# Graph layer: gated edge messages summed per destination node, then row normalisation

A Trainium2 kernel in raw Bass, and a series of changes to it. Each change is traced through the code, then its result is given.

The edges are cut into batches of seven 128-edge tiles and the batches into chunks, each with a 128-node window of `x`. The Pool queue gathers source rows: 22 held batches from `x` into `held_x`, then the remaining (ring) batches from `table` into the six-batch ring `gath`. For each batch the tensor queue spreads the window's projected rows over the edges (`own_side`), the vector queue subtracts the projected source rows, forms the logit and scales the source rows, the scalar queue applies the sigmoid, and `add_up` sums into `ps_sum`. At each chunk's end `take_sums` copies `ps_sum` out, `carry` feeds the sums into the next chunk, and `finish_rows` and `normalise` produce the output rows. Crossings between queues are ordered by counted semaphores, and a flag that `check_vector` derives from `judge`'s tests selects a general path after the window path.

## The inputs

The reference program's inputs, by name, type and shape:

~~~text
x: float32 [12500, 128]
src: int32 [412500]
dst: int32 [412500]
L0_gnn_W1: float32 [128, 128]
L0_gnn_b1: float32 [128]
L0_gnn_W2: float32 [128, 1]
L0_gnn_b2: float32 [1]
L0_gnn_W4: float32 [128, 128]
L0_gnn_b4: float32 [128]
~~~

## The kernel

This version passes the check below. Parts that the changes do not touch are left out, as marked.

~~~python
import concourse.bass as bass
from concourse import mybir
from contextlib import ExitStack
FP32 = mybir.dt.float32
BF16 = mybir.dt.bfloat16
I32 = mybir.dt.int32
ALU = mybir.AluOpType
ACT = mybir.ActivationFunctionType
AX = mybir.AxisListType
P = 128
F = 128
EPS = 1e-5
ROUND = 12582912.0
BT = 7
NB = 4
K = BT * NB
CHUNK = K * P
BATCH = BT * P
NEAR = 42
WK = 3 * NEAR
SW = F + 2
RB = 6
SLOTS = 4
DB = 2
HELD = 22
EARLY = 3
PAIRS = (BT + 1) // 2
STEPS = 4
GT = 4
COLS = 8
BANKS = 7
STAGES = 4
GU = 4
ZR = 10
class Sizes:
    def __init__(self, nodes, edges):
        self.nodes, self.edges = nodes, edges
        self.chunks = edges // CHUNK
        self.batches = self.chunks * NB
        left = edges - self.chunks * CHUNK
        assert 0 < left <= BATCH
        self.left = left
        self.full_tiles = edges // P
        self.last_rows = edges - self.full_tiles * P
        assert 0 < self.last_rows < P
        self.tiles = self.full_tiles + 1
        self.tail_tiles = self.tiles - self.chunks * K
        self.last_base = nodes - P
        self.gp = max(n for n in range(1, P) if edges % (n * GU) == 0 and nodes % (n * GU) == 0)
        self.edge_turns = edges // (self.gp * GU)
        self.node_tiles = nodes // self.gp
        self.tp = max(n for n in range(1, P + 1) if nodes % (n * GT) == 0)
        self.each = nodes // self.tp
        self.groups = self.each // GT
        self.held = [(h + 1) * self.batches // (HELD + 1) for h in range(HELD)]
        assert min(b - a for a, b in zip([0] + self.held, self.held)) > PAIRS * STEPS and self.groups > 16
class Chain:
    def __init__(self, eng, sem, before):
        self.eng, self.sem, self.count = eng, sem, before
    def __call__(self, ins):
        ins.then_inc(self.sem, 1)
        self.count = self.count + 1
        self.eng.wait_ge(self.sem, self.count)
def wait(eng, sem, value):
    if value > 0:
        eng.wait_ge(sem, value)
def build(nc, x, src, dst, W1, b1, W2, b2, W4, b4, x_cols, x_turned, src_tiles, dst_tiles, firsts, out):
    z = Sizes(x.shape[0], src.shape[0])
    with ExitStack() as ctx:
        def sb(name, shape, dt=FP32):
            return ctx.enter_context(nc.sbuf_tensor(name, shape, dt))
        def ps(name, shape, dt=FP32):
            return ctx.enter_context(nc.psum_tensor(name, shape, dt))
        def sem(name):
            return ctx.enter_context(nc.semaphore(name))
        def sems(name, n):
            return [sem(f"{name}{i}") for i in range(n)]
        acc = nc.dram_tensor("acc", (z.nodes + P, F + 1), FP32, kind="Internal").ap()
        table = nc.dram_tensor("table", (z.nodes, 2 * F), FP32, kind="Internal").ap()
        parts_of = nc.dram_tensor("parts_of", (SLOTS, 3 * P, F), BF16, kind="Internal").ap()
# ... lines 81 to 140 left out
        def in_arena(n):
            lo = taken[0]
            taken[0] = lo + n
            assert taken[0] <= RB * BT * 2 * F
            return arena[:, lo:lo + n]
        dst_at = in_arena(z.tiles).bitcast(I32)
        first_i = in_arena(z.batches + 1).bitcast(I32)
# ... lines 148 to 183 left out
        def ps_wgt(g):
            lo = (g % 2) * BT
            return ps_log[:, lo:lo + tiles_of(g)]
        const_in = sem("const_in")
        w_in = sem("w_in")
        iota_done = sem("iota_done")
        const_chain = sem("const_chain")
        const_done = sem("const_done")
        src_in = sems("src_in", EARLY + 1)
        dst_in = sem("dst_in")
        first_in = sem("first_in")
        base_chain = sem("base_chain")
        base_ready = sem("base_ready")
        rel_ready = sem("rel_ready")
        col_placed = sem("col_placed")
        group_in = sems("group_in", COLS)
        turned = sem("turned")
        turn_copied = sem("turn_copied")
        table_out = sems("table_out", STAGES)
        window_in = sems("window_in", 3)
        win_ready = sem("win_ready")
        own_ready = sem("own_ready")
        win_read = sem("win_read")
        high_ready = sem("high_ready")
        rest_ready = sem("rest_ready")
        mid_ready = sem("mid_ready")
        low_ready = sem("low_ready")
        parts_out = sems("parts_out", 2)
        parts_in = sems("parts_in", 2 * NB)
        rows_of_dst_in = sems("rows_of_dst_in", 2)
        held_in = sem("held_in")
        heldT_ready = sem("heldT_ready")
        heldT_copied = sem("heldT_copied")
        held_u_ready = sem("held_u_ready")
        held_u_copied = sem("held_u_copied")
        x_copied = sem("x_copied")
        gathered = sems("gathered", RB)
        away_ready = sem("away_ready")
        hot_ready = sem("hot_ready")
        z_ready = sem("z_ready")
        z_read = sem("z_read")
        relu_ready = sem("relu_ready")
        logit_ready = sem("logit_ready")
        wgt_ready = sem("wgt_ready")
        wgt_col_ready = sem("wgt_col_ready")
        hot_en_ready = sem("hot_en_ready")
        scaled = sem("scaled")
        summed = sem("summed")
        sums_out = sem("sums_out")
        carry_ready = sem("carry_ready")
        rows_chain = sem("rows_chain")
        rows_done = sem("rows_done")
        norm_chain = sem("norm_chain")
        y_ready = sem("y_ready")
        y_out = sems("y_out", 2)
        judge_chain = sem("judge_chain")
        judged = sem("judged")
        total_ready = sem("total_ready")
# ... lines 242 to 244 left out
        act_gate = sem("act_gate")
        pool_gate = sem("pool_gate")
        dve_gate = sem("dve_gate")
        g_clear = sem("g_clear")
        g_cleared = sem("g_cleared")
        g_tile = sem("g_tile")
        g_ids_in = sems("g_ids_in", GU)
        g_x_in = sems("g_x_in", GU)
        g_added = sems("g_added", GU)
        g_node_in = sems("g_node_in", GU)
        g_node_out = sems("g_node_out", GU)
        (g_theta_ready, g_thetaT_ready, g_thetaT_copied, g_hid_ready, g_relu_ready, g_logit_ready,
         g_wgt_ready, g_terms_ready, g_dst_ready, g_spread, g_same_ready, g_to_ready, g_sum_ready,
         g_rows_ready, g_xT_ready, g_xT_copied, g_lin_ready, g_y_ready, g_chain, gn_chain) = [
            sem(name) for name in (
                "g_theta_ready", "g_thetaT_ready", "g_thetaT_copied", "g_hid_ready", "g_relu_ready",
                "g_logit_ready", "g_wgt_ready", "g_terms_ready", "g_dst_ready", "g_spread",
                "g_same_ready", "g_to_ready", "g_sum_ready", "g_rows_ready", "g_xT_ready",
                "g_xT_copied", "g_lin_ready", "g_y_ready", "g_chain", "gn_chain")]
        last_chunk = z.chunks - 1
        all_batches = z.batches + 1
        first_tiles = RB * BT
        def chunk_of(g):
            return min(g // NB, last_chunk)
        def chunk_and_place(g):
            return chunk_of(g), g - chunk_of(g) * NB
        def end_of(c):
            return all_batches if c == last_chunk else (c + 1) * NB
        def tiles_of(g):
            return z.tail_tiles if g == z.batches else BT
        held_no = {g: h for h, g in enumerate(z.held)}
        ringed = [g for g in range(all_batches) if g not in held_no]
        place = {g: n for n, g in enumerate(ringed)}
        def slot_of(g):
            return (place[g] % RB) * BT
        def landed(g):
            return 16 * (BT * (place[g] // RB) + tiles_of(g))
        def held_step(g):
            for h, at in enumerate(z.held):
                n = g - (z.held[h - 1] + 1 if h else 0)
                if g < at:
                    return (h, n // STEPS, n % STEPS) if 0 <= n < PAIRS * STEPS else None
            return None
        def pair(q):
            return range(2 * q, min(BT, 2 * q + 2))
        def wait_for_table(eng):
            for s in range(STAGES):
                eng.wait_ge(table_out[s], 16 * len(range(s, z.groups, STAGES)))
            eng.wait_ge(x_copied, 16 * z.groups)
        def by_chunk(a, k):
            return a[:, 0:z.chunks * k].rearrange("p (c k) -> p c k", k=k)
        def by_batch(a):
            return a[:, 0:z.chunks * K].rearrange("p (c k) -> p c k", k=BT)
        def spread_over(a, n, k):
            return a[:, 0:n].rearrange("p (c a) -> p c a", a=1).to_broadcast([P, n, k])
        def place_bases(dve):
            v = nc.vector
            link = Chain(dve, base_chain, 0)
            dve.wait_ge(first_in, 16)
            n, c = z.batches, z.chunks
            link(v.tensor_scalar(base_i[:, :], by_chunk(first_i, NB)[:, :, 0], z.last_base, None, ALU.min))
            v.tensor_tensor(by_chunk(near_off, NB), by_chunk(first_i, NB), spread_over(base_i, c, NB), ALU.subtract)
            link(v.tensor_tensor(near_off[:, n:n + 1], first_i[:, n:n + 1], base_i[:, c - 1:c], ALU.subtract))
            link(v.tensor_scalar(near_off[:, :], near_off[:, :], 0.0, float(P - NEAR), ALU.max, ALU.min))
            link(v.tensor_scalar(near_row[:, :], near_off[:, :], 3.0, None, ALU.mult))
            v.tensor_copy(base_f[:, :], base_i[:, :]).then_inc(base_ready, 1)
            dve.wait_ge(base_ready, 1)
# ... lines 312 to 315 left out
        def place_rel(dve):
            v = nc.vector
            dve.wait_ge(dst_in, 16)
            lo = z.chunks * K
            v.tensor_tensor(by_chunk(rel, K), by_chunk(dst_at, K), spread_over(base_i, z.chunks, K), ALU.subtract)
            v.tensor_tensor(rel[:, lo:z.tiles], dst_at[:, lo:z.tiles],
                            base_i[:, last_chunk:z.chunks].to_broadcast([P, z.tiles - lo]), ALU.subtract)\
                .then_inc(rel_ready, 1)
            dve.wait_ge(rel_ready, 1)
        def in_table(a, k):
            return a.rearrange("(p i) f -> p i f", i=z.each)[:, k * GT:(k + 1) * GT, :]
        def load_group(sp, k):
            s = k % COLS
            sp.dma_start(group_cols[:, s, :, :], x_turned[:, k * GT:(k + 1) * GT, :]).then_inc(group_in[s], 16)
        def copy_x(sp, k):
            each = z.nodes // z.groups
            sp.dma_start(table[k * each:(k + 1) * each, F:2 * F], x[k * each:(k + 1) * each, :]).then_inc(x_copied, 16)
        def project_group(pe, k):
            s, bank = k % COLS, ps_group[k % BANKS]
            pe.wait_ge(group_in[s], 16 * (k // COLS + 1))
            wait(pe, turn_copied, k - BANKS + 1)
            for t in range(GT):
                last = nc.tensor.matmul(bank[0:z.tp, t, :], group_cols[:, s, t, :], w14[:, 0:F],
                                        start=True, stop=True)
            last.then_inc(turned, 1)
        def copy_group(act, k):
            s = k % STAGES
            act.wait_ge(turned, k + 1)
            wait(act, table_out[s], 16 * (k // STAGES))
            act.sem_inc(act_gate, 1)
            nc.scalar.copy(group_u[0:z.tp, s, :, :], ps_group[k % BANKS][0:z.tp, :, :]).then_inc(turn_copied, 1)
            act.wait_ge(turn_copied, k + 1)
            act.dma_start(in_table(table, k)[:, :, 0:F], group_u[0:z.tp, s, :, :]).then_inc(table_out[s], 16)
        def turn_held(pe, h, q):
            pe.wait_ge(held_in, 16 * BT * HELD)
            wait(pe, held_u_copied, h * PAIRS + q)
            for t, e in enumerate(pair(q)):
                last = nc.tensor.transpose(ps_hid[:, t * P:(t + 1) * P], held_x[:, h * BT + e, :], ident[:, :])
            last.then_inc(heldT_ready, 1)
        def copy_heldT(act, h, q):
            n = len(pair(q))
            act.wait_ge(heldT_ready, h * PAIRS + q + 1)
            wait(act, held_u_ready, h * PAIRS + q)
            nc.scalar.copy(held_xT[:, 0:n, :], ps_hid[:, 0:n * P].rearrange("p (t e) -> p t e", e=P))\
                .then_inc(heldT_copied, 1)
        def project_held(pe, h, q):
            pe.wait_ge(heldT_copied, h * PAIRS + q + 1)
            for t, e in enumerate(pair(q)):
                last = nc.tensor.matmul(ps_hid[:, (2 + t) * P:(3 + t) * P], held_xT[:, t, :], w14[:, 0:F],
                                        start=True, stop=True)
            last.then_inc(held_u_ready, 1)
        def copy_held(act, h, q):
            n = len(pair(q))
            act.wait_ge(held_u_ready, h * PAIRS + q + 1)
            if h:
                act.wait_ge(z_read, z.held[h - 1] + 1)
            nc.scalar.copy(held_u[:, 2 * q:2 * q + n, :],
                           ps_hid[:, 2 * P:(2 + n) * P].rearrange("p (t f) -> p t f", f=F)).then_inc(held_u_copied, 1)
        def load_parts(sp, g):
            buf = g % (2 * NB)
            row = sp.value_load(near_row[0:1, g:g + 1], min_val=0, max_val=3 * (P - NEAR))
            sp.dma_start(parts[0:WK, buf, :], parts_of[chunk_of(g) % SLOTS, bass.ds(row, WK), :])\
                .then_inc(parts_in[buf], 16)
        def store_parts(sp, c):
            sp.wait_ge(low_ready, c + 1)
            sp.sem_inc(sp_gate, 1)
            sp.dma_start(parts_of[c % SLOTS, :, :].rearrange("(p m) f -> p m f", m=3), stage[:, c % 2, :, :])\
                .then_inc(parts_out[c % 2], 16)
            sp.wait_ge(parts_out[c % 2], 16 * (c // 2 + 1))
            sp.sem_inc(sp_gate, 1)
            for g in range(c * NB, end_of(c)):
                load_parts(sp, g)
        def load_window(sp, c):
            base = sp.value_load(base_i[0:1, c:c + 1], min_val=0, max_val=z.last_base)
            sp.dma_start(winT[:, c % 2, :], x_cols[:, bass.ds(base, P)]).then_inc(window_in[c % 3], 16)
            sp.dma_start(window[:, c % 3, :], x[bass.ds(base, P), :]).then_inc(window_in[c % 3], 16)
        def store_result(sp, c):
            sp.wait_ge(y_ready, c + 1)
            if c:
                sp.wait_ge(y_out[(c - 1) % 2], 16 * ((c - 1) // 2 + 1))
            sp.sem_inc(sp_gate, 1)
            base = sp.value_load(base_i[0:1, c:c + 1], min_val=0, max_val=z.last_base)
            sp.dma_start(out[bass.ds(base, P), :], yout[:, c % 2, :]).then_inc(y_out[c % 2], 16)
        def load_src(sp, lo, hi, to):
            sp.dma_start(src_at[:, lo:hi], src_tiles[:, lo:hi]).then_inc(to, 16)
        def windows_sync(sp):
# ... lines 402 to 420 left out
            sp.wait_ge(base_ready, 1)
            sp.sem_inc(sp_gate, 1)
            load_window(sp, 0)
            for k in range(z.groups):
                copy_x(sp, k)
                if k + COLS < z.groups:
                    sp.wait_ge(turned, k + 1)
                    sp.sem_inc(sp_gate, 1)
                    load_group(sp, k + COLS)
            store_parts(sp, 0)
            for c in range(last_chunk + 1):
                if c < last_chunk:
                    wait(sp, rows_done, c - 1)
                    wait(sp, win_ready, c)
                    sp.sem_inc(sp_gate, 1)
                    load_window(sp, c + 1)
                    store_parts(sp, c + 1)
                if c:
                    store_result(sp, c - 1)
            store_result(sp, last_chunk)
            for q in range(2):
                sp.wait_ge(y_out[q], 16 * len(range(q, last_chunk + 1, 2)))
            sp.sem_inc(sp_gate, 1)
        def windows_gpsimd(pool):
            for h, g in enumerate(z.held):
                if h <= EARLY:
                    pool.wait_ge(src_in[h], 16 if h < EARLY else 16 * (EARLY + 1))
                    pool.sem_inc(pool_gate, 1)
                for t in range(BT):
                    ids = bass.IndirectOffsetOnAxis(ap=src_at[:, g * BT + t:g * BT + t + 1], axis=0)
                    nc.gpsimd.indirect_dma_start(held_x[:, h * BT + t, :], None, x, ids).then_inc(held_in, 16)
            wait_for_table(pool)
            pool.wait_ge(judged, 1)
            pool.sem_inc(pool_gate, 1)
            for n, g in enumerate(ringed):
                if n >= RB:
                    pool.wait_ge(scaled, ringed[n - RB] + 1)
                    pool.sem_inc(pool_gate, 1)
                if n >= 3:
                    pool.wait_ge(z_ready, ringed[n - 3] + 1)
                    pool.sem_inc(pool_gate, 1)
                for t in range(tiles_of(g)):
                    ids = bass.IndirectOffsetOnAxis(ap=src_at[:, g * BT + t:g * BT + t + 1], axis=0)
                    nc.gpsimd.indirect_dma_start(gath[:, slot_of(g) + t, :], None, table, ids)\
                        .then_inc(gathered[place[g] % RB], 16)
        def windows_tensor(pe):
            def own_side(g):
                b, buf = g % 2, g % (2 * NB)
                wait(pe, relu_ready, g - 1)
                pe.wait_ge(parts_in[buf], 16 * (g // (2 * NB) + 1))
                pe.wait_ge(hot_ready, g + 1)
                for t in range(tiles_of(g)):
                    last = nc.tensor.matmul(ps_z[b][:, t, :], hot_ne[0:WK, b, t * P:(t + 1) * P],
                                            parts[0:WK, buf, :], start=True, stop=True)
                last.then_inc(z_ready, 1)
            def carry(c):
                pe.wait_ge(carry_ready, c)
                pe.wait_ge(sums_out, c)
                nc.tensor.matmul(ps_sum[:, 0:SW], carry_sel[:, c % 2, :], sums[:, :], start=True, stop=False)
            def add_up(g):
                b = g % 2
                stop = g + 1 == end_of(chunk_of(g))
                pe.wait_ge(hot_en_ready, g + 1)
                pe.wait_ge(scaled, g + 1)
                pe.wait_ge(wgt_col_ready, g + 1)
                for t in range(tiles_of(g)):
                    last = nc.tensor.matmul(ps_sum[:, 0:SW], hot_en[:, b, t, :], scaled_x[:, b, t, :],
                                            start=(g == 0 and t == 0), stop=(stop and t == tiles_of(g) - 1))
                last.then_inc(summed, 1)
            def project_window(c):
                pe.wait_ge(window_in[c % 3], 32 * (c // 3 + 1))
                wait(pe, win_read, c)
                nc.tensor.matmul(ps_win[:, 0:2 * F], winT[:, c % 2, :], w14[:, :], start=True, stop=True)\
                    .then_inc(win_ready, 1)
            pe.wait_ge(w_in, 16 * 2)
            for k in range(z.groups):
                project_group(pe, k)
                if k == z.groups // 2:
                    pe.wait_ge(col_placed, 1)
                    project_window(0)
            pe.wait_ge(turn_copied, z.groups)
            check_tensor(pe)
            own_side(0)
            for g in range(all_batches):
                c, j = chunk_and_place(g)
                if g + 1 < all_batches:
                    own_side(g + 1)
                if j == 0 and c < last_chunk:
                    pe.wait_ge(hot_en_ready, g + 1)
                    project_window(c + 1)
                if j == 0 and c:
                    carry(c)
                add_up(g)
                if held_step(g):
                    h, q, step_no = held_step(g)
                    if step_no == 0:
                        turn_held(pe, h, q)
                    if step_no == 2:
                        project_held(pe, h, q)
        def windows_scalar(act):
            def load_dst_rows(p):
                lo, hi = p * DB * BATCH, min(z.edges, (p + 1) * DB * BATCH)
                nc.scalar.dma_start(dst_rows[0:WK, p % 2, 0:hi - lo],
                                    dst[lo:hi].rearrange("(a e) -> a e", a=1).to_broadcast([WK, hi - lo]))\
                    .then_inc(rows_of_dst_in[p % 2], 16)
            def distance(g):
                b, p, lo = g % 2, g // DB, g % DB * BATCH
                n = tiles_of(g) * P if g < z.batches else z.left
                wait(act, hot_ready, g - 1)
                act.wait_ge(rows_of_dst_in[p % 2], 16 * (p // 2 + 1))
                nc.scalar.activation(away[0:WK, b, 0:n], dst_rows[0:WK, p % 2, lo:lo + n], ACT.Abs,
                                     bias=neg_ids[0:WK, g:g + 1]).then_inc(away_ready, 1)
            def one_hot(g):
                b = g % 2
                n = tiles_of(g) * P if g < z.batches else z.left
                wait(act, z_ready, g - 1)
                act.wait_ge(away_ready, g + 1)
                nc.scalar.activation(hot_ne[0:WK, b, 0:n], away[0:WK, b, 0:n], ACT.Relu, bias=ones_col[0:WK, :],
                                     scale=-1.0).then_inc(hot_ready, 1)
            def gate(g):
                b, n = g % 2, tiles_of(g)
                wait(act, summed, g - 1)
                act.wait_ge(logit_ready, g + 1)
                nc.scalar.activation(ps_wgt(g), logit[:, b, 0:n], ACT.Sigmoid, bias=b2_col[:, :])\
                    .then_inc(wgt_ready, 1)
                nc.scalar.activation(scaled_x[:, b, 0:n, F], logit[:, b, 0:n], ACT.Sigmoid, bias=b2_col[:, :])\
                    .then_inc(wgt_col_ready, 1)
            def high(c):
                act.wait_ge(own_ready, c + 1)
                wait(act, parts_out[c % 2], 16 * (c // 2))
                nc.scalar.copy(stage[:, c % 2, 0, :], own[:, :]).then_inc(high_ready, 1)
            def mid(c):
                act.wait_ge(rest_ready, c + 1)
                nc.scalar.copy(stage[:, c % 2, 1, :], rest[:, :]).then_inc(mid_ready, 1)
# ... lines 555 to 568 left out
            for g in range(all_batches):
                c, j = chunk_and_place(g)
                if j == 2 and c < last_chunk:
                    mid(c + 1)
                gate(g)
                if j == 1 and c < last_chunk:
                    high(c + 1)
                if g + 2 < all_batches:
                    distance(g + 2)
                    one_hot(g + 2)
                if g % DB == DB - 1 and (g + 3) // DB * DB + DB < all_batches:
                    load_dst_rows((g + 3) // DB + 1)
                if held_step(g):
# ... lines 582 to 585 left out
                        copy_held(act, h, q)
        def inverse_root(link):
            v = nc.vector
            link(v.tensor_scalar(var[:, :], mv[:, 1:2], EPS, None, ALU.add))
            v.tensor_scalar(neg_half[:, :], var[:, :], -0.5, None, ALU.mult)
            link(v.tensor_scalar(bits[:, :], var[:, :].bitcast(I32), 1, None, ALU.logical_shift_right))
            link(v.tensor_scalar(rstd[:, :].bitcast(I32), bits[:, :], -1.0, float(0x5F3759DF), ALU.mult, ALU.add))
            for _ in range(3):
                link(v.scalar_tensor_tensor(square[:, :], rstd[:, :], rstd[:, :], neg_half[:, :],
                                            ALU.mult, ALU.mult))
                link(v.scalar_tensor_tensor(rstd[:, :], square[:, :], 1.5, rstd[:, :], ALU.add, ALU.mult))
        ROWS, NORM = 4, 9
        def windows_vector(dve):
            v = nc.vector
            def difference(g):
                b, n = g % 2, tiles_of(g)
                dve.wait_ge(z_ready, g + 1)
                if g in held_no:
                    dve.wait_ge(held_u_copied, (held_no[g] + 1) * PAIRS)
                    u = held_u[:, 0:n, :]
                else:
                    dve.wait_ge(gathered[place[g] % RB], landed(g))
                    u = gath[:, slot_of(g):slot_of(g) + n, 0:F]
                v.tensor_tensor(ps_z[b][:, 0:n, :], ps_z[b][:, 0:n, :], u, ALU.subtract).then_inc(z_read, 1)
                dve.wait_ge(z_read, g + 1)
            def weigh(g):
                b, n = g % 2, tiles_of(g)
                wait(dve, logit_ready, g)
                v.scalar_tensor_tensor(diff[:, 0:n, :], ps_z[b][:, 0:n, :], 0.0,
                                       w2_rows[:, :].rearrange("p (a f) -> p a f", a=1).to_broadcast([P, n, F]),
                                       ALU.max, ALU.mult).then_inc(relu_ready, 1)
            def add_logit(g):
                b, n = g % 2, tiles_of(g)
                wait(dve, wgt_col_ready, g - 1)
                dve.wait_ge(relu_ready, g + 1)
                v.tensor_reduce(logit[:, b, 0:n], diff[:, 0:n, :], AX.X, ALU.add).then_inc(logit_ready, 1)
            def one_hot_rows(g):
                b, n, lo = g % 2, tiles_of(g), g * BT
                wait(dve, summed, g - 1)
                v.tensor_tensor(hot_en[:, b, 0:n, :],
                                ps_col.rearrange("p (a n) -> p a n", a=1).to_broadcast([P, n, P]),
                                rel[:, lo:lo + n].rearrange("p (t a) -> p t a", a=1).to_broadcast([P, n, P]),
                                ALU.is_equal).then_inc(hot_en_ready, 1)
            def scale_rows(g):
                b, n = g % 2, tiles_of(g)
                rows = held_x[:, held_no[g] * BT:held_no[g] * BT + n, :] if g in held_no else \
                    gath[:, slot_of(g):slot_of(g) + n, F:2 * F]
                dve.wait_ge(wgt_ready, g + 1)
                v.tensor_tensor(scaled_x[:, b, 0:n, 0:F], rows,
                                ps_wgt(g).rearrange("p (t a) -> p t a", a=1).to_broadcast([P, n, F]), ALU.mult)\
                    .then_inc(scaled, 1)
            def take_sums(c):
                dve.wait_ge(summed, end_of(c))
                v.tensor_copy(sums[:, :], ps_sum[:, 0:SW]).then_inc(sums_out, 1)
            def take_window(c):
                dve.wait_ge(win_ready, c + 1)
                wait(dve, low_ready, c)
                v.tensor_tensor(own[:, :], ps_win[:, 0:F], b1_rows[:, :], ALU.add).then_inc(own_ready, 1)
                wait(dve, rows_done, c - 2)
                v.tensor_tensor(lin[:, c % 3, :], ps_win[:, F:2 * F], b4_rows[:, :], ALU.add).then_inc(win_read, 1)
            def take_high(c):
                dve.wait_ge(high_ready, c + 1)
                v.tensor_tensor(rest[:, :], own[:, :], stage[:, c % 2, 0, :], ALU.subtract).then_inc(rest_ready, 1)
            def low(c):
                dve.wait_ge(mid_ready, c + 1)
                v.tensor_tensor(stage[:, c % 2, 2, :], rest[:, :], stage[:, c % 2, 1, :], ALU.subtract)\
                    .then_inc(low_ready, 1)
            def select_carry(c):
                v.tensor_scalar(carry_sel[:, c % 2, :], col_minus_row[:, :], step[:, c:c + 1], None,
                                ALU.is_equal).then_inc(carry_ready, 1)
            def finish_rows(c):
                link = Chain(dve, rows_chain, c * ROWS)
                dve.wait_ge(sums_out, c + 1)
                dve.wait_ge(win_read, c + 1)
                link(v.tensor_scalar(sw1[:, :], sums[:, F:F + 1], 1.0, None, ALU.add))
                link(v.scalar_tensor_tensor(mix[:, :], window[:, c % 3, :], sw1[:, :],
                                            sums[:, 0:F], ALU.mult, ALU.subtract))
# ... lines 663 to 665 left out
                link(v.bn_stats(stats[:, :], y[:, :]))
                dve.sem_inc(dve_gate, 1)
                link(v.bn_aggr(mv[:, :], stats[:, :]))
            def normalise(c):
                link = Chain(dve, norm_chain, c * NORM)
                inverse_root(link)
                dve.sem_inc(dve_gate, 1)
                wait(dve, y_out[c % 2], 16 * (c // 2))
                v.scalar_tensor_tensor(yout[:, c % 2, :], y[:, :], mv[:, 0:1], rstd[:, :].to_broadcast([P, F]),
                                       ALU.subtract, ALU.mult).then_inc(y_ready, 1)
            def judge(piece):
# ... lines 677 to 695 left out
                if piece == 3:
                    for w, (e, most) in enumerate(((0, P - 1.0), (2, P - 1.0), (3, NEAR - 1.0), (5, NEAR - 1.0), (6, 0.0))):
                        v.tensor_scalar(wrong[:, w:w + 1], extremes[:, e:e + 1], most, None, ALU.is_gt)
                    for w, (e, least) in enumerate(((1, 0.0), (2, 0.0), (4, 0.0), (5, 0.0), (7, -float(P)))):
                        v.tensor_scalar(wrong[:, 5 + w:6 + w], extremes[:, e:e + 1], least, None, ALU.is_lt)
                    v.tensor_scalar(wrong[:, 10:11], base_f[:, 0:1], 0.0, None, ALU.not_equal)
                    link(v.tensor_scalar(wrong[:, 11:12], base_f[:, last_chunk:z.chunks], float(z.last_base), None,
                                         ALU.not_equal))
                    v.tensor_reduce(bad[:, :], wrong[:, :], AX.X, ALU.add).then_inc(judged, 1)
            place_bases(dve)
            place_rel(dve)
            select_carry(1)
            for piece in range(len(JUDGE)):
                judge(piece)
            dve.wait_ge(const_in, 16 * 6)
            take_window(0)
            take_high(0)
            low(0)
            check_vector(dve)
            for g in range(all_batches):
                c, j = chunk_and_place(g)
                difference(g)
                weigh(g)
                if j == 0 and c:
                    take_sums(c - 1)
                if j == 2 and c < last_chunk:
                    low(c + 1)
                add_logit(g)
                if j == 1 and c < last_chunk:
                    take_window(c + 1)
                one_hot_rows(g)
                scale_rows(g)
                if j == 1 and c < last_chunk:
                    take_high(c + 1)
                if j == 1 and c:
                    finish_rows(c - 1)
                if j == 2 and c:
                    normalise(c - 1)
                if j == 3 and c + 2 <= last_chunk:
                    select_carry(c + 2)
            take_sums(last_chunk)
            finish_rows(last_chunk)
            normalise(last_chunk)
        JUDGE = (0, 2, 3, 4)
        def constants_gpsimd(pool):
            nc.gpsimd.iota(col_minus_row[:, :], [[1, P]], base=0, channel_multiplier=-1,
                           allow_small_or_imprecise_dtypes=True).then_inc(iota_done, 1)
            nc.gpsimd.iota(row_no[:, :], [[0, 1]], base=0, channel_multiplier=1,
                           allow_small_or_imprecise_dtypes=True).then_inc(iota_done, 1)
        def constants_vector(dve):
            v = nc.vector
            dve.wait_ge(iota_done, 2)
            link = Chain(dve, const_chain, 0)
            v.tensor_scalar(ident[:, :], col_minus_row[:, :], 0.0, None, ALU.is_equal)
            v.tensor_scalar(before[:, :], col_minus_row[:, :], 0.0, None, ALU.is_lt)
            v.tensor_scalar(ps_col, col_minus_row[:, :], row_no[:, :], None, ALU.add).then_inc(col_placed, 1)
            link(v.tensor_scalar(part_no[:, :], row_no[:, :], 1.0, 1.0 / 3.0, ALU.subtract, ALU.mult))
            link(v.tensor_scalar(node_no[:, :], part_no[:, :], ROUND, None, ALU.add))
            link(v.tensor_scalar(node_no[:, :], node_no[:, :], ROUND, None, ALU.subtract))
            v.memset(ones_col[:, :], 1.0)
            v.memset(scaled_x[:, :, :, F + 1:SW], 1.0)
            v.memset(hot_ne[:, :, :], 0.0)
            v.tensor_scalar(spare_row[:, :], row_no[:, :], float(z.nodes), None, ALU.add).then_inc(const_done, 1)
            dve.wait_ge(const_done, 1)
        def check_tensor(pe):
            pe.wait_ge(judged, 1)
            nc.tensor.matmul(ps_log[0:1, 0:1], bad[:, :], ones_col[:, :], start=True, stop=True)\
                .then_inc(total_ready, 1)
        def check_vector(dve):
            link = Chain(dve, flag_chain, 0)
            dve.wait_ge(total_ready, 1)
            link(nc.vector.tensor_scalar(flag_f[0:1, :], ps_log[0:1, 0:1], 1.0, None, ALU.min))
            nc.vector.tensor_copy(flag[0:1, :], flag_f[0:1, :]).then_inc(flag_ready, 1)
        G, tiles = z.gp, z.edge_turns * GU
        def edge_tiles(eng, tile):
            with eng.Fori(0, z.edge_turns) as i:
                for u in range(GU):
                    tile(i * GU + u, i, u)
        def node_tiles(eng, tile):
            with eng.Fori(0, z.node_tiles // GU) as i:
                for u in range(GU):
                    tile(i * GU + u, i, u)
        def general_sync(sp):
# ... lines 779 to 786 left out
            sp.wait_ge(g_cleared, 16 * (per // ZR + 1))
            sp.sem_inc(g_tile, 1)
            def edge(t, i, u):
                sp.wait_ge(g_tile, t + 1)
                sp.dma_start(g_src[0:G, :], src[bass.ds(t * G, G)].rearrange("(p a) -> p a", a=1))\
                    .then_inc(g_ids_in[u], 16)
                sp.dma_start(g_dst[0:G, :], dst[bass.ds(t * G, G)].rearrange("(p a) -> p a", a=1))\
                    .then_inc(g_ids_in[u], 16)
            def node(n, i, u):
                sp.dma_start(g_acc[0:G, :], acc[bass.ds(n * G, G), :]).then_inc(g_node_in[u], 16)
                sp.dma_start(g_x[0:G, :], x[bass.ds(n * G, G), :]).then_inc(g_node_in[u], 16)
                sp.wait_ge(g_y_ready, n + 1)
                sp.dma_start(out[bass.ds(n * G, G), :], yout[0:G, 0, :]).then_inc(g_node_out[u], 16)
                sp.wait_ge(g_node_out[u], 16 * (i + 1))
                sp.sem_inc(sp_gate, 1)
            edge_tiles(sp, edge)
            sp.wait_ge(g_tile, tiles + 1)
            node_tiles(sp, node)
        def general_gpsimd(pool):
            def edge(t, i, u):
                pool.wait_ge(g_ids_in[u], 32 * (i + 1))
                pool.sem_inc(pool_gate, 1)
                for to, ids in ((g_xs, g_src), (g_xd, g_dst)):
                    nc.gpsimd.indirect_dma_start(to[0:G, :], None, x,
                                                 bass.IndirectOffsetOnAxis(ap=ids[0:G, :], axis=0))\
                        .then_inc(g_x_in[u], 16)
                pool.wait_ge(g_rows_ready, t + 1)
                pool.sem_inc(pool_gate, 1)
                nc.gpsimd.indirect_dma_start(acc, bass.IndirectOffsetOnAxis(ap=g_to[0:G, :], axis=0),
                                             g_rows[0:G, :], None, compute_op=ALU.add)\
                    .then_inc(g_added[u], 16)
                pool.wait_ge(g_added[u], 16 * (i + 1))
                pool.sem_inc(g_tile, 1)
            edge_tiles(pool, edge)
# ... lines 821 to 838 left out
            def node(n, i, u):
                pe.wait_ge(g_node_in[u], 32 * (i + 1))
                nc.tensor.transpose(ps_rel[1][:, 0:G], g_x[0:G, :], ident[0:G, 0:G]).then_inc(g_xT_ready, 1)
                pe.wait_ge(g_xT_copied, n + 1)
                nc.tensor.matmul(ps_win[0:G, 0:F], g_xT[:, 0:G], w14[:, F:2 * F], start=True, stop=True)\
                    .then_inc(g_lin_ready, 1)
# ... lines 845 to 847 left out
            def edge(t, i, u):
                act.wait_ge(g_thetaT_ready, t + 1)
                nc.scalar.copy(g_thetaT[:, 0:G], ps_rel[1][:, 0:G]).then_inc(g_thetaT_copied, 1)
                act.wait_ge(g_hid_ready, t + 1)
                nc.scalar.activation(g_hidden[:, 0:G], ps_hid[:, 0:G], ACT.Relu, bias=b1_col[:, :])\
                    .then_inc(g_relu_ready, 1)
                act.wait_ge(g_logit_ready, t + 1)
                nc.scalar.activation(g_wgt[0:G, :], ps_log[0:G, 0:1], ACT.Sigmoid, bias=b2_col[0:G, :])\
                    .then_inc(g_wgt_ready, 1)
            def node(n, i, u):
                act.wait_ge(g_xT_ready, n + 1)
                nc.scalar.copy(g_xT[:, 0:G], ps_rel[1][:, 0:G]).then_inc(g_xT_copied, 1)
            edge_tiles(act, edge)
            node_tiles(act, node)
        def general_vector(dve):
            EDGE, NODE = 4, 14
# ... lines 864 to 906 left out
            node_tiles(dve, node)
        def unless_placed(eng, general):
            eng.wait_ge(flag_ready, 1)
            asked = eng.value_load(flag[0:1, :], min_val=0, max_val=1)
            with eng.If(asked > 0):
                general(eng)
        block = ctx.enter_context(nc.Block())
        @block.sync
        def _(sp):
            windows_sync(sp)
            unless_placed(sp, general_sync)
        @block.gpsimd
        def _(pool):
            constants_gpsimd(pool)
            windows_gpsimd(pool)
            unless_placed(pool, general_gpsimd)
        @block.tensor
        def _(pe):
            pe.wait_ge(const_done, 1)
            windows_tensor(pe)
            unless_placed(pe, general_tensor)
        @block.scalar
        def _(act):
            act.wait_ge(const_done, 1)
            windows_scalar(act)
            unless_placed(act, general_scalar)
        @block.vector
        def _(dve):
            constants_vector(dve)
            windows_vector(dve)
            unless_placed(dve, general_vector)
_INS = ["x", "src", "dst", "L0_gnn_W1", "L0_gnn_b1", "L0_gnn_W2", "L0_gnn_b2", "L0_gnn_W4", "L0_gnn_b4"]
# ... lines 939 to 951 left out
def kernel(**inputs):
    import concourse.bacc as _bacc
    from concourse import mybir as _mybir
    from concourse.bass_utils import run_bass_kernel_spmd as _run
    nc = _bacc.Bacc("TRN2", target_bir_lowering=False, num_devices=1)
    arrays = lay_out(inputs)
    args = [nc.dram_tensor(name, a.shape, _mybir.dt.from_np(a.dtype), kind="ExternalInput").ap()
            for name, a in arrays.items()]
    out = nc.dram_tensor("out", arrays["in_x"].shape, _mybir.dt.float32, kind="ExternalOutput").ap()
    build(nc, *args, out)
    r = _run(nc, [arrays], core_ids=[0])
    return r.results[0]["out"]
~~~

## The check

Each version is built for the chip and then run in the instruction-level simulator with its race detector on. The run must end, and the outputs must be finite and agree with the reference within bounds. A version can fail by a data race (a PSUM bank conflict among them), a semaphore race, a deadlock, NaN or inf, wrong values, a read of memory that it has not written, or a refusal by the build. The simulator fills memory that was never written with NaN and refuses most reads of bytes that still belong to an earlier tile.

## Change 1, to the kernel above

This one passes the check and is taken as given; a later change starts from it.

~~~diff
--- before.py
+++ after.py
@@ -19,11 +19,13 @@
 NEAR = 42
 WK = 3 * NEAR
 SW = F + 2
+AHEAD = 5
 RB = 6
 SLOTS = 4
 DB = 2
 HELD = 22
 EARLY = 3
+PACE = {10: 12, 13: 18, 16: 24}
 PAIRS = (BT + 1) // 2
 STEPS = 4
 GT = 4
@@ -211,13 +213,13 @@
         parts_out = sems("parts_out", 2)
         parts_in = sems("parts_in", 2 * NB)
         rows_of_dst_in = sems("rows_of_dst_in", 2)
-        held_in = sem("held_in")
+        held_in = sems("held_in", AHEAD)
         heldT_ready = sem("heldT_ready")
         heldT_copied = sem("heldT_copied")
         held_u_ready = sem("held_u_ready")
         held_u_copied = sem("held_u_copied")
         x_copied = sem("x_copied")
-        gathered = sems("gathered", RB)
+        gathered = sems("gathered", AHEAD)
         away_ready = sem("away_ready")
         hot_ready = sem("hot_ready")
         z_ready = sem("z_ready")
@@ -277,8 +279,12 @@
         place = {g: n for n, g in enumerate(ringed)}
         def slot_of(g):
             return (place[g] % RB) * BT
-        def landed(g):
-            return 16 * (BT * (place[g] // RB) + tiles_of(g))
+        def first_of(g):
+            return place[g] * BT
+        def wait_landed(eng, g):
+            end = first_of(g) + tiles_of(g)
+            for m in range(end - AHEAD, end):
+                eng.wait_ge(gathered[m % AHEAD], 16 * (m // AHEAD + 1))
         def held_step(g):
             for h, at in enumerate(z.held):
                 n = g - (z.held[h - 1] + 1 if h else 0)
@@ -347,7 +353,8 @@
             act.wait_ge(turn_copied, k + 1)
             act.dma_start(in_table(table, k)[:, :, 0:F], group_u[0:z.tp, s, :, :]).then_inc(table_out[s], 16)
         def turn_held(pe, h, q):
-            pe.wait_ge(held_in, 16 * BT * HELD)
+            for m in range(HELD * BT - AHEAD, HELD * BT):
+                pe.wait_ge(held_in[m % AHEAD], 16 * (m // AHEAD + 1))
             wait(pe, held_u_copied, h * PAIRS + q)
             for t, e in enumerate(pair(q)):
                 last = nc.tensor.transpose(ps_hid[:, t * P:(t + 1) * P], held_x[:, h * BT + e, :], ident[:, :])
@@ -446,9 +453,16 @@
                 if h <= EARLY:
                     pool.wait_ge(src_in[h], 16 if h < EARLY else 16 * (EARLY + 1))
                     pool.sem_inc(pool_gate, 1)
+                if h in PACE:
+                    pool.wait_ge(turned, PACE[h])
+                    pool.sem_inc(pool_gate, 1)
                 for t in range(BT):
+                    m = h * BT + t
+                    if m >= AHEAD:
+                        pool.wait_ge(held_in[m % AHEAD], 16 * (m // AHEAD))
+                        pool.sem_inc(pool_gate, 1)
                     ids = bass.IndirectOffsetOnAxis(ap=src_at[:, g * BT + t:g * BT + t + 1], axis=0)
-                    nc.gpsimd.indirect_dma_start(held_x[:, h * BT + t, :], None, x, ids).then_inc(held_in, 16)
+                    nc.gpsimd.indirect_dma_start(held_x[:, m, :], None, x, ids).then_inc(held_in[m % AHEAD], 16)
             wait_for_table(pool)
             pool.wait_ge(judged, 1)
             pool.sem_inc(pool_gate, 1)
@@ -460,9 +474,13 @@
                     pool.wait_ge(z_ready, ringed[n - 3] + 1)
                     pool.sem_inc(pool_gate, 1)
                 for t in range(tiles_of(g)):
+                    m = first_of(g) + t
+                    if m >= AHEAD:
+                        pool.wait_ge(gathered[m % AHEAD], 16 * (m // AHEAD))
+                        pool.sem_inc(pool_gate, 1)
                     ids = bass.IndirectOffsetOnAxis(ap=src_at[:, g * BT + t:g * BT + t + 1], axis=0)
                     nc.gpsimd.indirect_dma_start(gath[:, slot_of(g) + t, :], None, table, ids)\
-                        .then_inc(gathered[place[g] % RB], 16)
+                        .then_inc(gathered[m % AHEAD], 16)
         def windows_tensor(pe):
             def own_side(g):
                 b, buf = g % 2, g % (2 * NB)
@@ -604,7 +622,7 @@
                     dve.wait_ge(held_u_copied, (held_no[g] + 1) * PAIRS)
                     u = held_u[:, 0:n, :]
                 else:
-                    dve.wait_ge(gathered[place[g] % RB], landed(g))
+                    wait_landed(dve, g)
                     u = gath[:, slot_of(g):slot_of(g) + n, 0:F]
                 v.tensor_tensor(ps_z[b][:, 0:n, :], ps_z[b][:, 0:n, :], u, ALU.subtract).then_inc(z_read, 1)
                 dve.wait_ge(z_read, g + 1)
@@ -716,14 +734,14 @@
                 c, j = chunk_and_place(g)
                 difference(g)
                 weigh(g)
-                if j == 0 and c:
-                    take_sums(c - 1)
                 if j == 2 and c < last_chunk:
                     low(c + 1)
                 add_logit(g)
                 if j == 1 and c < last_chunk:
                     take_window(c + 1)
                 one_hot_rows(g)
+                if j == 0 and c:
+                    take_sums(c - 1)
                 scale_rows(g)
                 if j == 1 and c < last_chunk:
                     take_high(c + 1)
~~~

## Change 2, on top of change 1

~~~diff
--- before.py
+++ after.py
@@ -19,7 +19,7 @@
 NEAR = 42
 WK = 3 * NEAR
 SW = F + 2
-AHEAD = 5
+AHEAD = 3
 RB = 6
 SLOTS = 4
 DB = 2
@@ -219,7 +219,7 @@
         held_u_ready = sem("held_u_ready")
         held_u_copied = sem("held_u_copied")
         x_copied = sem("x_copied")
-        gathered = sems("gathered", AHEAD)
+        gathered = sems("gathered", RB)
         away_ready = sem("away_ready")
         hot_ready = sem("hot_ready")
         z_ready = sem("z_ready")
@@ -469,9 +469,6 @@
             for n, g in enumerate(ringed):
                 if n >= RB:
                     pool.wait_ge(scaled, ringed[n - RB] + 1)
-                    pool.sem_inc(pool_gate, 1)
-                if n >= 3:
-                    pool.wait_ge(z_ready, ringed[n - 3] + 1)
                     pool.sem_inc(pool_gate, 1)
                 for t in range(tiles_of(g)):
                     m = first_of(g) + t
~~~

The change lowers `AHEAD` to three, allocates `RB` semaphores for `gathered`, and removes the Pool queue's wait on `z_ready` before a ring batch is gathered. Two things are to be checked: whether the wait on `scaled` alone keeps a gather from overwriting a `gath` slot that is still to be read, and whether `wait_landed` with three semaphores in use covers every tile of a batch.

`slot_of(g)` is `(place[g] % RB) * BT`, so ring batch n reuses the seven slots of ring batch n - 6. Two steps read them, both on the vector queue: `difference`, closed by a wait on `z_read`, and then `scale_rows`, which raises `scaled` once per batch. `pool.wait_ge(scaled, ringed[n - RB] + 1)` therefore passes only after both reads. The removed wait counted `own_side`, whose matmuls read `hot_ne` and `parts` and never `gath`.

Gather m adds 16 to `gathered[m % 3]`; entries 3 to 5 stay idle. Before gather m the Pool queue waits for `16 * (m // 3)`, the full sum of that entry's earlier gathers, so each entry has at most one gather in flight. For the first ring batch `end` is 7, and `wait_landed` asks for 32 on entry 1, 32 on entry 2 and 48 on entry 0: two, two and three gathers, all seven tiles. Only the last ring batch can have fewer than `BT` tiles, so m has no gap, and three consecutive values of m always reach all three entries. `turn_held` likewise waits on held gathers 151, 152 and 153, one on each of the three `held_in` entries.

Verdict: it passes the check.

Result: the version passed the check.

## Change 3, on top of change 2

~~~diff
--- before.py
+++ after.py
@@ -469,6 +469,9 @@
             for n, g in enumerate(ringed):
                 if n >= RB:
                     pool.wait_ge(scaled, ringed[n - RB] + 1)
+                    pool.sem_inc(pool_gate, 1)
+                if n >= 3:
+                    pool.wait_ge(z_ready, ringed[n - 3] + 1)
                     pool.sem_inc(pool_gate, 1)
                 for t in range(tiles_of(g)):
                     m = first_of(g) + t
~~~

The change restores the Pool queue's wait on `z_ready` for the ring batch three places back, before the gathers of each ring batch from the fourth on. Two things are to be checked: whether the tensor queue can reach that `z_ready` count without rows from the gathers held behind the wait, and whether each `gathered` semaphore carries increments from only one unfinished gather at a time.

`z_ready` rises once per batch, and at ring batch n the Pool queue asks for batch g = `ringed[n - 3]`. From g = 2 on, the tensor queue issues `own_side(g)` after `add_up(g - 2)`, which needs `scaled` to be g - 1, and after any held step of batch g - 2. `own_side(g)` waits for `relu_ready` g - 1, for `hot_ready` g + 1, raised by `one_hot(g)` after `gate(g - 2)`, and for `parts_in`, whose chunk was finished by `low` in batch g - 2 or earlier. All of these stop at the rows of batch g - 2. Held rows are issued before the ring loop, and ring rows that early have a place below n - 3, issued before this wait. No circle closes.

Gather m adds 16 to `gathered[m % 3]`, and the Pool queue first waits there for `16 * (m // 3)`. Exactly m // 3 gathers precede it on that entry, so the count needs every increment of gather m - 3. Gather 7, for instance, waits for 32 on entry 1, from gathers 1 and 4. The restored wait stands before the tile loop and alters none of these counts, so one unfinished gather per entry remains the limit.

Verdict: it passes the check.

Result: the version passed the check.

## Change 4, to the kernel above

~~~diff
--- before.py
+++ after.py
@@ -19,11 +19,13 @@
 NEAR = 42
 WK = 3 * NEAR
 SW = F + 2
+AHEAD = 3
 RB = 6
 SLOTS = 4
 DB = 2
 HELD = 22
 EARLY = 3
+PACE = {10: 12, 13: 18, 16: 24}
 PAIRS = (BT + 1) // 2
 STEPS = 4
 GT = 4
@@ -279,6 +281,9 @@
             return (place[g] % RB) * BT
         def landed(g):
             return 16 * (BT * (place[g] // RB) + tiles_of(g))
+        ring_gathers = [(g, t) for g in ringed for t in range(tiles_of(g))]
+        def landed_so_far(g, t):
+            return 16 * (BT * (place[g] // RB) + t + 1)
         def held_step(g):
             for h, at in enumerate(z.held):
                 n = g - (z.held[h - 1] + 1 if h else 0)
@@ -446,7 +451,13 @@
                 if h <= EARLY:
                     pool.wait_ge(src_in[h], 16 if h < EARLY else 16 * (EARLY + 1))
                     pool.sem_inc(pool_gate, 1)
+                if h in PACE:
+                    pool.wait_ge(turned, PACE[h])
+                    pool.sem_inc(pool_gate, 1)
                 for t in range(BT):
+                    if h * BT + t >= AHEAD:
+                        pool.wait_ge(held_in, 16 * (h * BT + t - AHEAD + 1))
+                        pool.sem_inc(pool_gate, 1)
                     ids = bass.IndirectOffsetOnAxis(ap=src_at[:, g * BT + t:g * BT + t + 1], axis=0)
                     nc.gpsimd.indirect_dma_start(held_x[:, h * BT + t, :], None, x, ids).then_inc(held_in, 16)
             wait_for_table(pool)
@@ -460,6 +471,10 @@
                     pool.wait_ge(z_ready, ringed[n - 3] + 1)
                     pool.sem_inc(pool_gate, 1)
                 for t in range(tiles_of(g)):
+                    if n * BT + t >= AHEAD:
+                        g_in, t_in = ring_gathers[n * BT + t - AHEAD]
+                        pool.wait_ge(gathered[place[g_in] % RB], landed_so_far(g_in, t_in))
+                        pool.sem_inc(pool_gate, 1)
                     ids = bass.IndirectOffsetOnAxis(ap=src_at[:, g * BT + t:g * BT + t + 1], axis=0)
                     nc.gpsimd.indirect_dma_start(gath[:, slot_of(g) + t, :], None, table, ids)\
                         .then_inc(gathered[place[g] % RB], 16)
@@ -716,14 +731,14 @@
                 c, j = chunk_and_place(g)
                 difference(g)
                 weigh(g)
-                if j == 0 and c:
-                    take_sums(c - 1)
                 if j == 2 and c < last_chunk:
                     low(c + 1)
                 add_logit(g)
                 if j == 1 and c < last_chunk:
                     take_window(c + 1)
                 one_hot_rows(g)
+                if j == 0 and c:
+                    take_sums(c - 1)
                 scale_rows(g)
                 if j == 1 and c < last_chunk:
                     take_high(c + 1)
~~~

The change sets out to limit gathers to three in flight by waits on running counts of the existing `held_in` and `gathered` semaphores, paces held gathers with `turned`, and moves `take_sums` after `one_hot_rows`. Two things are to be checked: whether each running count on `held_in` or `gathered` identifies which gathers have landed, and whether `take_sums` still reads `ps_sum` before `carry` overwrites it.

Every held gather adds 16 to the one semaphore `held_in`, and `h * BT + t >= AHEAD` is false for gathers 0, 1 and 2, so all three are issued unheld. Gather 3 then waits for `16 * (3 - 3 + 1)`, one gather's worth, meant as gather 0. The Trainium skill's page "DMA: Bandwidth & Descriptors" states that a transfer's engines finish independently, and that on a shared semaphore a later transfer's completions can fill an earlier one's count. Gather 1 or 2 can meet this wait as well as gather 0, so the count names no gather.

The waits on `landed_so_far` have the same fault in mid-batch, but the Pool queue reaches them after all held gathers. On a chip both waits only set depth: rows are read behind the full sums `16 * BT * HELD` and `landed(g)`, so no row would be read before it lands.

`carry(c)` waits for `sums_out` c, which `take_sums(c - 1)` raises after copying `ps_sum`, so the move is ordered. The race stands at the `held_in` wait before gather 3.

Verdict: it fails with a semaphore race.

Result: the version failed with a semaphore race.

~~~text
SemaphoreRace: Pool (I-12299) waits for semaphore $151 held_in >= 16, which can be met by Pool (I-12291) (incremented it to 16) and also by Pool (I-12297) (incremented it to 48): on hardware the wait may pass after either.
~~~
